# A change to a kernel

A Trainium2 kernel in raw Bass for eight cores. Each change is traced through the code before it is run; then its result is given, and at the end why.

## The inputs

From the reference program:

~~~python
kernel_name = 'mk_sandwich_d1_jaxref_1024_ed3015'
def setup_inputs(seed: int = 0):
    np.random.seed(seed)
    _w = jnp.asarray
    def _L0_attn_setup():
        import jax, jax.numpy as jnp
        import numpy as np
        B, L, C = (2, 4096, 1024)
        H, WIN = (16, 128)
        D = C // H
        key = jax.random.key(seed)
        ks = jax.random.split(key, 9)
        s = 0.02
        return {'x': jax.random.normal(ks[0], (B, L, C), jnp.float32), 'wq': jax.random.normal(ks[1], (C, C), jnp.float32) * s, 'bq': jnp.zeros((C,), jnp.float32), 'wk': jax.random.normal(ks[2], (C, C), jnp.float32) * s, 'bk': jnp.zeros((C,), jnp.float32), 'wv': jax.random.normal(ks[3], (C, C), jnp.float32) * s, 'bv': jnp.zeros((C,), jnp.float32), 'wo': jax.random.normal(ks[4], (C, C), jnp.float32) * s, 'bo': jnp.zeros((C,), jnp.float32)}
    _L0_attn_in = _L0_attn_setup()
    def _L0_ffn_setup():
        import jax, jax.numpy as jnp
        import numpy as np
        B, S, D_MODEL, D_HIDDEN = (4, 2048, 1024, 4096)
        def act_quant(x):
            scale = 127.0 / jnp.clip(jnp.max(jnp.abs(x), axis=-1, keepdims=True), 1e-05)
            return jnp.clip(jnp.round(x * scale), -128, 127) / scale
        def weight_quant(w):
            scale = 1.0 / jnp.clip(jnp.mean(jnp.abs(w)), 1e-05)
            return jnp.clip(jnp.round(w * scale), -1, 1) / scale
        def bit_linear(x, w):
            xq = x + jax.lax.stop_gradient(act_quant(x) - x)
            wq = w + jax.lax.stop_gradient(weight_quant(w) - w)
            return jnp.einsum('bsd,hd->bsh', xq, wq)
        def depthwise_conv1d(x_bcl, w, b):
            y = jax.lax.conv_general_dilated(x_bcl, w, window_strides=(1,), padding=[(1, 1)], dimension_numbers=('NCH', 'OIH', 'NCH'), feature_group_count=x_bcl.shape[1])
            return y + b[None, :, None]
        key = jax.random.key(seed)
        ks = jax.random.split(key, 5)
        lim1 = 1.0 / np.sqrt(D_MODEL)
        lim2 = 1.0 / np.sqrt(D_HIDDEN)
        limc = 1.0 / np.sqrt(3.0)
        return {'x': jax.random.normal(ks[0], (B, S, D_MODEL), dtype=jnp.float32), 'w1': jax.random.uniform(ks[1], (D_HIDDEN, D_MODEL), jnp.float32, -lim1, lim1), 'conv_w': jax.random.uniform(ks[2], (D_HIDDEN, 1, 3), jnp.float32, -limc, limc), 'conv_b': jax.random.uniform(ks[3], (D_HIDDEN,), jnp.float32, -limc, limc), 'w2': jax.random.uniform(ks[4], (D_MODEL, D_HIDDEN), jnp.float32, -lim2, lim2)}
    _L0_ffn_in = _L0_ffn_setup()
    _d = {
        "L0_attn_x": _L0_attn_in["x"],
        "L0_attn_wq": _L0_attn_in["wq"],
        "L0_attn_bq": _L0_attn_in["bq"],
        "L0_attn_wk": _L0_attn_in["wk"],
        "L0_attn_bk": _L0_attn_in["bk"],
        "L0_attn_wv": _L0_attn_in["wv"],
        "L0_attn_bv": _L0_attn_in["bv"],
        "L0_attn_wo": _L0_attn_in["wo"],
        "L0_attn_bo": _L0_attn_in["bo"],
        "L0_ffn_w1": _L0_ffn_in["w1"],
        "L0_ffn_conv_w": _L0_ffn_in["conv_w"],
        "L0_ffn_conv_b": _L0_ffn_in["conv_b"],
        "L0_ffn_w2": _L0_ffn_in["w2"],
    }
    _x0 = _d["L0_attn_x"]
    _d["L0_attn_x"] = jax.random.normal(jax.random.fold_in(jax.random.key(seed), 1), (8, 2048, 1024), dtype=_x0.dtype)
    del _x0
    return _d
~~~

## The kernel

This version passes the check below. Parts that the changes do not touch are left out, as marked.

~~~python
import contextlib
import itertools
import numpy as np
import concourse.bass as bass
import concourse.mybir as mybir
from concourse.bass_utils import run_bass_kernel_spmd
F32 = mybir.dt.float32
BF16 = mybir.dt.bfloat16
I16 = mybir.dt.int16
F8 = mybir.dt.float8e4
AF = mybir.ActivationFunctionType
ALU = mybir.AluOpType
AXX = mybir.AxisListType.X
T = 2048
D = 1024
NT = T // 128
NC = D // 128
# ... lines 18 to 20 left out
HCH = 32
TS = 256
NS = T // TS
EPS = 1e-5
def build_nc():
# ... lines 26 to 29 left out
    dx = din("x", [T, D])
    dw = {k: din(k, [D, D]) for k in ("wq", "wk", "wv", "wo")}
    dbq = din("bq", [128, NC])
    dbk = din("bk", [128, NC])
    dbv = din("bv", [1, D])
    dbo = din("bo", [1, D])
    dw1t = din("w1t", [D, DH])
    dw2t = din("w2t", [DH, D])
# ... lines 38 to 42 left out
    dout = nc.dram_tensor("out", [T, D], F32, kind="ExternalOutput").ap()
    dx2 = nc.dram_tensor("x2sp", [T, D], F32, kind="Internal").ap()
    dw1f = nc.dram_tensor("w1f8", [128, NC * DH], F8, kind="Internal").ap()
    dx3t = nc.dram_tensor("x3tsp", [NT, 128, D], BF16, kind="Internal").ap()
# ... lines 47 to 59 left out
    bqs = sb(whole, "bqs", [128, NC], F32)
    bks = sb(whole, "bks", [128, NC], F32)
# ... lines 62 to 81 left out
    PRO = [q + ofs for q in range(4) for ofs in (0, 4, 8)]
    def v_turn(t):
        return [(t - VLAG[ofs], ofs) for ofs in range(2) if 0 <= t - VLAG[ofs] < NT]
# ... lines 85 to 99 left out
    B2all = sb(b2, "B2all", [128, NT * D], BF16, "right")
    B2 = [B2all[:, t * D:(t + 1) * D] for t in range(NT)]
    B2r = B2all.ap().rearrange("p (t a h d) -> p t a h d", t=NT, a=NP, h=2)
    bwo = contextlib.ExitStack()
    wvs = sb(bwo, "wvs", [128, NC * D], BF16, "right")
    st1 = contextlib.ExitStack()
    B1all = sb(st1, "B1all", [128, NC * T], BF16)
    B1 = [B1all[:, c * T:(c + 1) * T] for c in range(NC)]
# ... lines 108 to 112 left out
    wqs = [sb(st1, f"wqs{i}", [128, NC * 128], BF16) for i in range(2)]
    wks = [sb(st1, f"wks{i}", [128, NC * 128], BF16) for i in range(2)]
    bvB = sb(st1, "bvB", [128, D], F32)
    xin = [sb(st1, f"xin_{i}", [128, D], F32) for i in range(4)]
    x1b = [sb(st1, f"x1b_{i}", [128, D], BF16) for i in range(2)]
# ... lines 118 to 180 left out
    def slot_free(e, r):
# ... lines 182 to 186 left out
        elif kind == "guard":
# ... lines 188 to 196 left out
    with nc.Block() as blk:
# ... lines 198 to 235 left out
        def _(e):
            def x_transposes(t):
                e.wait_ge(s_l1a, t + 1)
                for q in range(2):
                    if t >= 1:
                        e.wait_ge(s_tev, 2 * (t - 1) + q + 1)
                    for c in range(4 * q, 4 * q + 4):
                        ins = e.matmul(pS[q][:, (c % 4) * 128:(c % 4 + 1) * 128],
                                       x1b[t % 2][:, c * 128:(c + 1) * 128], iden[:, :],
                                       start=True, stop=True)
                    ins.then_inc(s_l1t, 1)
            def v_half(t, ofs):
                r = v_seq.index((t, ofs))
                e.wait_ge(s_tev, 2 * t + 2)
                if t == 0:
                    e.wait_ge(s_wv[ofs], 16)
                if r >= 4:
                    e.wait_ge(s_vev, r - 3)
                for ic in range(NC):
                    ins = e.matmul(pV[r % 4][:, :], B1[ic][:, t * 128:(t + 1) * 128],
                                   wvs[:, ic * D + ofs * 512:ic * D + (ofs + 1) * 512],
                                   start=(ic == 0), stop=(ic == NC - 1))
                ins.then_inc(s_vmm, 1)
            def qk_half(G, half):
# ... lines 260 to 262 left out
                if half == 0:
                    if G == 0:
                        e.wait_ge(s_wq0, 16)
                    elif G == 4:
                        e.wait_ge(s_wk0, 16)
                    elif G == 8:
                        e.wait_ge(s_wq1, 16)
                    elif G == 12:
                        e.wait_ge(s_wk1, 16)
                    elif i == 0:
                        e.wait_ge(s_wqk[p % 2], 32 * (p // 2))
                    slot_free(e, r)
                for ic in range(4 * half, 4 * half + 4):
                    ins = e.matmul(pQ[r % 2][:, :], wt[:, ic * 128:(ic + 1) * 128],
                                   B1[ic][:, (i % 4) * 512:(i % 4 + 1) * 512],
                                   start=(ic == 0), stop=(ic == NC - 1))
                if half == 1:
                    ins.then_inc(s_qk, 1)
# ... lines 281 to 311 left out
            def values(w):
# ... lines 313 to 318 left out
                for h in range(2):
                    hd = 2 * p + h
                    o = ((w % 2) * 2 + h) * 65
                    for jx in (qb - 1, qb, qb + 1):
# ... lines 323 to 328 left out
                        ins = e.matmul(pO[(w // 2) % 2][:, o:o + 65], keys, vals[:, hd * 65:hd * 65 + 65],
                                       start=(jx == qb - 1), stop=(jx == qb + 1))
                ins.then_inc(s_av, 1)
# ... lines 332 to 416 left out
        def _(e):
# ... lines 418 to 428 left out
            for ofs in range(2):
                e.dma_start(out=wvs.ap().rearrange("p (i c) -> p i c", i=NC)[:, :, ofs * 512:(ofs + 1) * 512],
                            in_=dw["wv"].rearrange("(i p) c -> p i c", p=128)[:, :, ofs * 512:(ofs + 1) * 512]
                            ).then_inc(s_wv[ofs], 16)
# ... lines 433 to 455 left out
            for i in range(2):
                e.wait_ge(s_av, 88 + 10 * i)
                e.dma_start(out=wvs.ap().rearrange("p (i c) -> p i c", i=NC)[:, 4 * i:4 * i + 4, :],
# ... lines 459 to 462 left out
        def _(e):
            nonlocal nv
            def ownwait(ins):
                nonlocal nv
                ins.then_inc(s_v, 1)
# ... lines 468 to 483 left out
            def v_evac(t, ofs):
                r = v_seq.index((t, ofs))
# ... lines 486 to 488 left out
                e.scalar_tensor_tensor(
                    out=VA[t].ap().rearrange("p (h c) -> p h c", c=65)[:, ofs * 8:(ofs + 1) * 8, 0:64],
                    in0=pV[r % 4][:, :], scalar=1.0, in1=bvB[:, ofs * 512:(ofs + 1) * 512],
# ... lines 492 to 496 left out
            def qk_max(G):
# ... lines 498 to 500 left out
                ins = e.reduce_max(qk8[p % 2][:, i:i + 1], src[p % 2][:, (i % 4) * 512:(i % 4 + 1) * 512],
                                   axis=AXX, apply_absolute_value=True)
                if i == 7:
                    ownwait(ins)
# ... lines 505 to 516 left out
            def mean_col(i):
# ... lines 518 to 521 left out
                ownwait(e.tensor_scalar(out=mwc[:, i:i + 1], in0=msum[:, :], scalar1=1.0 / (D * DH),
# ... lines 523 to 598 left out
    w1r = sb(ffnw, "w1r", [128, NC * DH], F8)
    w2r = B2all.ap().bitcast(F8)
    diag = sb(ffnw, "diag", [128, 3 * HCH * 128], BF16)
    x3w = [sb(ffnw, f"x3w_{i}", [128, NC * 260], BF16) for i in range(2)]
    xh = sb(ffnw, "xh", [128, NT * 2 * NC], BF16)
    xhr = xh.ap().rearrange("p (t k c) -> p t k c", t=NT, k=2)
    RA = 12
    Ab = [sb(ffnw, f"Ab_{i}", [128, 258], BF16) for i in range(RA)]
    Hs = sb(ffnw, "Hs", [128, HCH * TS], F32)
    apar = sb(ffnw, "apar", [128, 4 * TS], F32)
    amx = sb(ffnw, "amx", [128, TS], F32)
    borow = sb(ffnw, "borow", [2, D], BF16)
    bo2, bolo = Hs[0:2, 0:D], Hs[0:2, D:2 * D]
    bohi = Hs[0:2, 2 * D:2 * D + D // 2].bitcast(BF16)
    tm = sb(ffnw, "tm", [128, 11264], F32)
    xre = [tm[:, i * D:(i + 1) * D] for i in range(3)]
    x2f = [tm[:, 3072 + i * D:3072 + (i + 1) * D] for i in range(3)]
    xcn = [tm[:, 6144 + i * D:6144 + (i + 1) * D] for i in range(2)]
    aT = [tm[:, 8192 + i * 512:8704 + i * 512].bitcast(BF16) for i in range(2)]
# ... lines 618 to 623 left out
    t16f = [tm[:, 2048 + i * 512:2560 + i * 512].bitcast(I16) for i in range(2)]
    x2re = [tm[:, 3072 + i * D:3072 + (i + 1) * D] for i in range(2)]
    x4b = [tm[:, 5120 + i * D:5120 + (i + 1) * D] for i in range(2)]
    H2q = [wvs.ap(), tm[:, 7168:11264].bitcast(BF16)]
    wst4 = [x2re[0], x2re[1], x4b[0], x4b[1]]
    st12 = sb(ffnw, "st12", [128, 12], F32)
    agA = [sb(ffnw, f"agA_{i}", [128, 2], F32) for i in range(2)]
    veA = [sb(ffnw, f"veA_{i}", [128, 1], F32) for i in range(2)]
    rsA = [sb(ffnw, f"rsA_{i}", [128, 1], F32) for i in range(2)]
    nbA = [sb(ffnw, f"nbA_{i}", [128, 1], F32) for i in range(2)]
    agB = [sb(ffnw, f"agB_{i}", [128, 2], F32) for i in range(3)]
    veB = [sb(ffnw, f"veB_{i}", [128, 1], F32) for i in range(3)]
    rsB = [sb(ffnw, f"rsB_{i}", [128, 1], F32) for i in range(3)]
    amx1 = sb(ffnw, "amx1", [128, 1], F32)
    qsc = sb(ffnw, "qsc", [128, 1], F32)
    dqs = sb(ffnw, "dqs", [128, 1], F32)
    mh4 = sb(ffnw, "mh4", [128, 1], F32)
    ones1 = sb(ffnw, "ones1", [2, 128], BF16)
    vmx = sb(ffnw, "vmx", [128, 2], F32)
    vrc = sb(ffnw, "vrc", [128, 2], F32)
    sg = [sb(ffnw, f"sg_{i}", [128, 2], F32) for i in range(3)]
    sg2 = [sb(ffnw, f"sg2_{i}", [128, 2], F32) for i in range(3)]
    st24 = sb(ffnw, "st24", [128, 24], F32)
    ag4 = sb(ffnw, "ag4", [128, 4], F32)
    vae = sb(ffnw, "vae", [128, 2], F32)
    mhalf = sb(ffnw, "mhalf", [128, 2], F32)
    rsq = sb(ffnw, "rsq", [128, 2], F32)
    rrn = sb(ffnw, "rrn", [128, 2], F32)
    nbn = sb(ffnw, "nbn", [128, 2], F32)
    pA = [ps(ffnw, f"pA_{i}", [128, 512], F32) for i in range(3)]
    pC = ps(ffnw, "pC", [128, 512], F32)
    pM = [ps(ffnw, f"pM_{i}", [128, 512], F32) for i in range(4)]
    ptr = pA[2].ap().bitcast(BF16)
    s_x3l = sems("s_x3l", 2)
    s_w1, s_dg, s_bo = sem("s_w1"), sem("s_dg"), sem("s_bo")
    s_xre = sems("s_xre", 3)
    s_x2st = sems("s_x2st", 3)
    s_x3st = sems("s_x3st", 2)
    (s_otr, s_oev, s_pomm, s_oaggr, s_orr, s_onb, s_y, s_x2, s_x2agg, s_x2rr, s_xc, s_x3q, s_x3tr,
     s_x3ev, s_o1, s_brow, s_q16) = (sem(n) for n in (
         "s_otr", "s_oev", "s_pomm", "s_oaggr", "s_orr", "s_onb", "s_y", "s_x2", "s_x2agg", "s_x2rr",
         "s_xc", "s_x3q", "s_x3tr", "s_x3ev", "s_o1", "s_brow", "s_q16"))
    s_x2l = sems("s_x2l", 2)
    s_out = sems("s_out", 2)
    s_w2ld = sems("s_w2ld", 4)
    s_w2r, s_w2t, s_xhl = sem("s_w2r"), sem("s_w2t"), sem("s_xhl")
    (s_amm, s_aev, s_cmm, s_silu, s_amx, s_vtr, s_dgr, s_bc, s_sxB, s_hi, s_h2q, s_mm2,
     s_vae, s_rsq, s_x2n, s_x4, s_cvd) = (sem(n) for n in (
         "s_amm", "s_aev", "s_cmm", "s_silu", "s_amx", "s_vtr", "s_dgr", "s_bc", "s_sxB",
         "s_hi", "s_h2q", "s_mm2", "s_vae", "s_rsq", "s_x2n", "s_x4", "s_cvd"))
    dgv = diag.ap().rearrange("p (n q) -> p n q", q=128)
    iden9 = iden.ap().rearrange("p (a q) -> p a q", a=1).to_broadcast([128, 9, 128])
    cw3 = cws.ap().rearrange("p (n q) -> p n q", q=1).to_broadcast([128, 3 * HCH, 128])
# ... lines 677 to 683 stand in the diff
        return n < 2 * HCH or n % 2 == 0
    pe_count = list(itertools.accumulate(int(on_pe(n)) for n in range(NCK)))
    def act_order(s):
        order, todo = [], []
        for h in range(HCH):
            order.append(("A", h))
            if h >= 2 and on_pe(s * HCH + h - 2):
                order.append(("S", h - 2))
            if not on_pe(s * HCH + h):
                todo.append(h)
            if h >= 8 and h % 2 == 1 and todo:
                order.append(("S", todo.pop(0)))
        for h in (HCH - 2, HCH - 1):
            if on_pe(s * HCH + h):
                order.append(("S", h))
        return order + [("S", h) for h in todo]
# ... lines 700 to 705 stand in the diff
        else:
            e.wait_ge(s_cvd, n + 1 - pe_count[n])
    def silu_done(e, s, hs):
        e.wait_ge(s_silu, s * HCH + max(silu_at[s].index(h) for h in hs) + 1)
    def tap(k, h):
        return cws[:, 3 * h + k:3 * h + k + 1]
    def x3_dst(t):
        return x3w[t // 2].ap().rearrange("p (c n) -> p c n", n=260)[
            :, :, 2 + (t % 2) * 128:2 + (t % 2 + 1) * 128]
    with nc.Block() as blk:
        @blk.sync
        def _(e):
            def xre_load(t):
                e.dma_start(out=xre[t % 3], in_=dx[t * 128:(t + 1) * 128, :]).then_inc(s_xre[t % 3], 16)
            def w1_load(d):
                e.dma_start(out=w1r[:, d * DH:(d + 1) * DH], in_=dw1f[:, d * DH:(d + 1) * DH]
                            ).then_inc(s_w1, 16)
            def x2_store(t):
                e.wait_ge(s_x2, t + 1)
                e.dma_start(out=dx2[t * 128:(t + 1) * 128, :], in_=x2f[t % 3]).then_inc(s_x2st[t % 3], 16)
            def x3_store(t):
                e.wait_ge(s_x3ev, t + 1)
                e.dma_start(out=dx3t[t, :, :], in_=x3st[t % 2]).then_inc(s_x3st[t % 2], 16)
            def x3_load(s):
                e.wait_ge(s_amm, (s - 1) * HCH)
                for i in range(2):
                    t = 2 * s + i
                    e.wait_ge(s_x3st[t % 2], 16 * ((t - 4) // 2 + 1))
                    e.dma_start(out=x3w[s % 2].ap().rearrange("p (c n) -> p c n", n=260)[
                                    :, :, 2 + i * 128:2 + (i + 1) * 128],
                                in_=dx3t[t, :, :].rearrange("p (c n) -> p c n", n=128)
                                ).then_inc(s_x3l[s % 2], 16)
            def x2_load(sm):
                for i in range(2):
                    t = sm * 2 + i
                    if sm >= 1:
                        e.wait_ge(s_x4, 4 * sm - 2 + 2 * i)
                    e.dma_start(out=x2re[i], in_=dx2[t * 128:(t + 1) * 128, :]).then_inc(s_x2l[i], 16)
            def out_store(sm):
                for i in range(2):
                    t = sm * 2 + i
                    e.wait_ge(s_x4, 2 * t + 2)
                    e.dma_start(out=dout[t * 128:(t + 1) * 128, :], in_=x4b[i]).then_inc(s_out[i], 16)
            e.dma_start(out=bo2, in_=dbo[0:1, :].partition_broadcast(2)).then_inc(s_bo, 16)
            for t in range(3):
# ... lines 751 to 757 stand in the diff
                        xre_load(t + 3)
# ... lines 759 to 766 stand in the diff
            e.wait_ge(s_q16, NT)
            for k in range(HCH):
                if k == 18:
                    x3_load(2)
                if k >= 4:
                    e.wait_ge(s_w2r, k - 3)
                e.dma_start(out=wst4[k % 4], in_=dw2t[k * 128:(k + 1) * 128, :]).then_inc(s_w2ld[k % 4], 16)
            e.wait_ge(s_w2r, HCH)
            x2_load(0)
            for s in range(NS):
                if 1 <= s < NS - 2:
                    x3_load(s + 2)
                if s >= 1:
                    out_store(s - 1)
                    x2_load(s)
            out_store(NS - 1)
            for i in range(2):
                e.wait_ge(s_out[i], 16 * NS)
# ... lines 785 to 802 stand in the diff
                for c in range(NC):
                    ins = e.transpose(ptr[:, c * 128:(c + 1) * 128], x3q[:, c * 128:(c + 1) * 128], iden[:])
                ins.then_inc(s_x3tr, 1)
            def project(t):
                e.wait_ge(s_oev, t + 1)
                for ofs in range(2):
                    if t >= 2:
                        e.wait_ge(s_y, t - 1)
                    po = pM[2 * (t % 2) + ofs]
                    for c in range(NC):
                        e.matmul(po[:, :], aT[t % 2][:, c * 128:(c + 1) * 128],
                                 wvs[:, c * D + ofs * 512:c * D + (ofs + 1) * 512],
                                 start=(c == 0), stop=False)
                    if t == 0:
                        e.wait_ge(s_brow, 1)
                    ins = e.matmul(po[:, :], ones1[:, :], borow[:, ofs * 512:(ofs + 1) * 512],
                                   start=False, stop=True)
                ins.then_inc(s_pomm, 1)
            def a_chunk(n):
                s, h = n // HCH, n % HCH
                if n == 0:
                    e.wait_ge(s_w1, 128)
                if h == 0:
                    if s < 2:
                        e.wait_ge(s_x3ev, 2 * s + 2)
                    else:
                        e.wait_ge(s_x3l[s % 2], 32 * (s // 2))
                    e.wait_ge(s_xhl, s + 1)
                if n == HCH:
                    e.wait_ge(s_x3ev, NT)
                elif n < HCH + 3:
                    if n >= 2:
                        e.wait_ge(s_aev, n - 1 if n < HCH else n - 2)
                else:
                    e.wait_ge(s_aev, n - 2)
                for d in range(NC):
                    ins = e.matmul(pA[bank(n)][:, 0:258],
                                   w1r[:, d * DH + h * 128:d * DH + (h + 1) * 128],
                                   x3w[s % 2][:, d * 260 + 1:d * 260 + 259],
                                   start=(d == 0), stop=(d == NC - 1))
                ins.then_inc(s_amm, 1)
            def conv_chunk(n):
                sl, h = n // HCH, n % HCH
                if sl == 0:
# ... lines 847 to 858 stand in the diff
                e.wait_ge(s_amx, s + 1)
                e.transpose(pC[:, 0:128], amx[:, 0:128], idenf[:])
                e.transpose(pC[:, 128:256], amx[:, 128:256], idenf[:]).then_inc(s_vtr, 1)
            def scale_broadcast(s):
                e.wait_ge(s_dgr, s + 1)
                e.matmul(pC[:, 256:512], ones2[:, :], dgr, start=True, stop=True).then_inc(s_bc, 1)
            def mm2_chunk(sm, i, h):
                if h % 4 == 0:
                    e.wait_ge(s_h2q, sm * 8 + h // 4 + 1)
                if sm == 0 and i == 0:
                    e.wait_ge(s_w2t, h + 1)
                for ofs in range(2):
                    if h == 0 and sm >= 1:
                        e.wait_ge(s_x4, 4 * (sm - 1) + i * 2 + ofs + 1)
                    ins = e.matmul(
                        pM[i * 2 + ofs][:, :],
                        H2q[sm % 2][:, h * TS + i * 128:h * TS + (i + 1) * 128],
                        w2r[:, h * D + ofs * 512:h * D + (ofs + 1) * 512],
                        start=(h == 0), stop=(h == HCH - 1))
                if h == HCH - 1:
                    ins.then_inc(s_mm2, 1)
            def first_slice():
                a_chunk(0)
                a_chunk(1)
                for h in range(HCH):
                    if h + 2 < HCH:
                        a_chunk(h + 2)
                    conv_chunk(h)
# ... lines 887 to 901 stand in the diff
            for _ in first:
                pass
            e.wait_ge(s_y, NT)
            a_chunk(HCH)
            a_chunk(HCH + 1)
            for s in range(1, NS):
                for h in range(HCH):
                    n = s * HCH + h
                    if n + 2 < NCK:
                        a_chunk(n + 2)
                    if n == HCH:
                        scale_transposes(0)
                        scale_broadcast(0)
                    if on_pe(n):
                        conv_chunk(n)
                for i in range(2):
                    for h in range(HCH):
                        mm2_chunk(s - 1, i, h)
                        if i == 0 and h == 31:
                            scale_transposes(s)
                        if i == 1 and h == 8:
                            scale_broadcast(s)
            for i in range(2):
                for h in range(HCH):
                    mm2_chunk(NS - 1, i, h)
        @blk.scalar
        def _(e):
            def o_evac(t):
                e.wait_ge(s_otr, t + 1)
                if t >= 2:
                    e.wait_ge(s_pomm, t - 1)
                e.copy(aT[t % 2], ptr[:, :]).then_inc(s_oev, 1)
            def centre(t):
                e.wait_ge(s_x2agg, t + 1)
                if t >= 2:
                    e.wait_ge(s_q16, t - 1)
                e.activation(out=xcn[t % 2], in_=x2f[t % 3], func=AF.Identity,
                             bias=agB[t % 3][:, 0:1], scale=-1.0).then_inc(s_xc, 1)
            def project_norm(t):
                e.wait_ge(s_onb, t + 1)
                if t >= 3:
                    e.wait_ge(s_xc, t - 2)
                    e.wait_ge(s_x2st[t % 3], 16 * (t // 3))
                for ofs in range(2):
                    ins = e.activation(out=x2f[t % 3][:, ofs * 512:(ofs + 1) * 512],
                                       in_=pM[2 * (t % 2) + ofs][:, :], func=AF.Identity,
                                       bias=nbA[t % 2][:, :], scale=rsA[t % 2][:, :])
                ins.then_inc(s_y, 1)
            def x3_scale(t):
                e.wait_ge(s_q16, t + 1)
                if t >= 1:
                    e.wait_ge(s_x3tr, t)
                e.activation(out=x3q, in_=q16, func=AF.Identity, bias=0.0, scale=dqs[:, :]
                             ).then_inc(s_x3q, 1)
            def x3_evac(t):
                e.wait_ge(s_x3tr, t + 1)
                if t >= 6:
                    e.wait_ge(s_x3st[t % 2], 16 * ((t - 4) // 2))
                if t < 4:
                    e.copy(x3_dst(t), ptr.rearrange("p (c q) -> p c q", q=128))
                else:
                    e.copy(x3st[t % 2], ptr[:, :])
                e.copy(xhr[:, t, :, :], ptr.rearrange("p (c q) -> p q c", q=128)[:, 0:128:127, :]
                       ).then_inc(s_x3ev, 1)
            def a_evac(n):
                sl, h = n // HCH, n % HCH
                e.wait_ge(s_amm, n + 1)
                if n >= RA:
                    conv_done(e, n - RA)
                ins = e.copy(Ab[n % RA][:, :], pA[bank(n)][:, 0:258])
                if not on_pe(n):
                    e.wait_ge(s_hi, (sl - 1) * 8 + h // 4 + 1)
                    ins = e.activation(out=Hs[:, h * TS:(h + 1) * TS], in_=pA[bank(n)][:, 1:1 + TS],
                                       func=AF.Identity, bias=0.0, scale=tap(1, h))
                ins.then_inc(s_aev, 1)
            def silu(n):
                sl, h = n // HCH, n % HCH
                hx = Hs[:, h * TS:(h + 1) * TS]
# ... lines 980 to 986 stand in the diff
                    if kind == "A":
                        a_evac(s * HCH + h)
                    else:
                        silu(s * HCH + h)
                    yield
            first = slice_chunks(0)
            def chunks(k):
# ... lines 994 to 1006 stand in the diff
                    centre(t - 1)
                if t < NT:
# ... lines 1009 to 1016 stand in the diff
                for _ in slice_chunks(s):
                    pass
        @blk.gpsimd
        def _(e):
            def halo_cols(s):
                xw = x3w[s % 2].ap().rearrange("p (c n) -> p n c", n=260)
                e.wait_ge(s_x3ev, min(2 * s + 3, NT))
                if s >= 2:
                    e.wait_ge(s_amm, (s - 1) * HCH)
                if s == 0:
                    e.memset(xw[:, 1, :], 0.0)
                else:
                    e.tensor_copy(xw[:, 1, :], xhr[:, 2 * s - 1, 1, :])
                if s == NS - 1:
                    e.memset(xw[:, 258, :], 0.0).then_inc(s_xhl, 1)
                else:
                    e.tensor_copy(xw[:, 258, :], xhr[:, 2 * s + 2, 0, :]).then_inc(s_xhl, 1)
            def row_power(sm, i):
                e.wait_ge(s_vae, 2 * sm + i + 1)
                e.tensor_tensor(rsq[:, i:i + 1], vae[:, i:i + 1], mhalf[:, i:i + 1], ALU.pow
                                ).then_inc(s_rsq, 1)
            e.wait_ge(s_o1, 1)
            for t in range(NT + 1):
                if t < NT:
                    e.wait_ge(s_oaggr, t + 1)
                    e.tensor_tensor(rsA[t % 2][:, :], veA[t % 2][:, :], mh4[:, :], ALU.pow
                                    ).then_inc(s_orr, 1)
                if t >= 1:
                    e.wait_ge(s_x2agg, t)
                    e.tensor_tensor(rsB[(t - 1) % 3][:, :], veB[(t - 1) % 3][:, :], mh4[:, :], ALU.pow
                                    ).then_inc(s_x2rr, 1)
                if t < NT:
                    e.wait_ge(s_y, t + 1)
                    e.wait_ge(s_xre[t % 3], 16 * (t // 3 + 1))
                    e.tensor_tensor(x2f[t % 3], x2f[t % 3], xre[t % 3], ALU.add).then_inc(s_x2, 1)
                if t < 10:
                    e.tensor_tensor(dgv[:, 9 * t:9 * t + 9, :], iden9, cw3[:, 9 * t:9 * t + 9, :],
                                    ALU.mult).then_inc(s_dg, 1)
                elif t == 10:
                    e.tensor_tensor(dgv[:, 90:96, :], iden9[:, 0:6, :], cw3[:, 90:96, :],
                                    ALU.mult).then_inc(s_dg, 1)
                if t == FT - 1:
                    halo_cols(0)
                if t == FT + 2:
                    halo_cols(1)
            for s in range(NS):
                if s >= 1:
                    row_power(s - 1, 0)
                if s + 2 < NS:
                    halo_cols(s + 2)
                if s >= 1:
                    row_power(s - 1, 1)
# ... lines 1069 to 1071 left out
        def _(e):
            nonlocal nv
            def ownwait(ins):
                nonlocal nv
                ins.then_inc(s_v, 1)
                nv += 1
                e.wait_ge(s_v, nv)
            def o_stats(t):
                e.wait_ge(s_pomm, t + 1)
                e.bn_stats(st12[:, 0:6], pM[2 * (t % 2)][:, :])
                ownwait(e.bn_stats(st12[:, 6:12], pM[2 * (t % 2) + 1][:, :]))
# ... lines 1083 to 1085 left out
            def x2_stats(t):
                e.wait_ge(s_x2, t + 1)
                e.bn_stats(st12[:, 0:6], x2f[t % 3][:, 0:512])
                ownwait(e.bn_stats(st12[:, 6:12], x2f[t % 3][:, 512:1024]))
                ownwait(e.bn_aggr(agB[t % 3][:, :], st12[:, :]))
                e.tensor_scalar(out=veB[t % 3][:, :], in0=agB[t % 3][:, 1:2], scalar1=EPS, scalar2=None,
                                op0=ALU.add).then_inc(s_x2agg, 1)
# ... lines 1093 to 1096 left out
            def x3_quant(t):
                e.wait_ge(s_xc, t + 1)
                ownwait(e.reduce_max(amx1[:, :], xcn[t % 2], axis=AXX, apply_absolute_value=True))
                e.wait_ge(s_x2rr, t + 1)
                ownwait(e.tensor_scalar(out=amx1[:, :], in0=amx1[:, :], scalar1=rsB[t % 3][:, :],
                                        scalar2=1e-5, op0=ALU.mult, op1=ALU.max))
                if t >= 1:
                    e.wait_ge(s_q16, t)
                ownwait(e.reciprocal(qsc[:, :], amx1[:, :]))
                ownwait(e.tensor_scalar(out=qsc[:, :], in0=qsc[:, :], scalar1=rsB[t % 3][:, :],
                                        scalar2=127.0, op0=ALU.mult, op1=ALU.mult))
                if t >= 1:
                    e.wait_ge(s_x3q, t)
                ownwait(e.tensor_scalar(out=dqs[:, :], in0=amx1[:, :], scalar1=-1.0 / 127.0,
                                        scalar2=None, op0=ALU.mult))
                e.tensor_tensor(q16, xcn[t % 2], qsc[:, 0:1].to_broadcast([128, D]), ALU.mult
                                ).then_inc(s_q16, 1)
            def row_stats(sm, i):
                e.wait_ge(s_mm2, 2 * sm + i + 1)
                for ofs in range(2):
                    k = i * 2 + ofs
                    ins = e.bn_stats(st24[:, k * 6:(k + 1) * 6], pM[k][:, :])
                ownwait(ins)
# ... lines 1120 to 1123 left out
            def row_out(sm, i):
# ... lines 1125 to 1134 left out
                for ofs in range(2):
                    e.scalar_tensor_tensor(
                        out=x4b[i][:, ofs * 512:(ofs + 1) * 512], in0=pM[i * 2 + ofs][:, :],
                        scalar=rrn[:, i:i + 1], in1=x2re[i][:, ofs * 512:(ofs + 1) * 512],
                        op0=ALU.mult, op1=ALU.add).then_inc(s_x4, 1)
            def conv(n):
                h = n % HCH
                hx = Hs[:, h * TS:(h + 1) * TS]
                e.wait_ge(s_aev, n + 1)
                ownwait(e.scalar_tensor_tensor(out=hx, in0=Ab[n % RA][:, 0:TS], scalar=tap(0, h),
                                               in1=hx, op0=ALU.mult, op1=ALU.add))
                e.scalar_tensor_tensor(out=hx, in0=Ab[n % RA][:, 2:2 + TS], scalar=tap(2, h),
                                       in1=hx, op0=ALU.mult, op1=ALU.add).then_inc(s_cvd, 1)
            def quant_round(g):
                e.wait_ge(s_hi, g + 1)
                if g == 0:
                    e.wait_ge(s_pomm, NT)
                if g == 8:
                    e.wait_ge(s_x3ev, NT)
# ... lines 1154 to 1157 left out
                e.tensor_copy(H2q[(g // 8) % 2][:, (g % 8) * 4 * TS:(g % 8 + 1) * 4 * TS],
                              Hi[g % 3]).then_inc(s_h2q, 1)
            def quant_scale(g):
                if g >= 3:
                    e.wait_ge(s_h2q, g - 2)
                e.tensor_tensor(Hi[g % 3].rearrange("p (a q) -> p a q", q=TS)[:, :, :],
                                Hs[:, (g % 8) * 4 * TS:(g % 8 + 1) * 4 * TS].rearrange(
                                    "p (a q) -> p a q", q=TS), sxB4, ALU.mult
                                ).then_inc(s_hi, 1)
            def w2_signs():
                e.wait_ge(s_otr, NT)
                for k0 in range(0, HCH, 2):
# ... lines 1170 to 1177 left out
                    for k in (k0, k0 + 1):
                        e.wait_ge(s_w2r, k + 1)
                        e.tensor_scalar(out=w2r[:, k * D:(k + 1) * D], in0=t16f[k % 2],
                                        scalar1=1.0, scalar2=-1.0, op0=ALU.min, op1=ALU.max,
                                        saturate=False).then_inc(s_w2t, 1)
                        yield
            def absmax(s, g):
                silu_done(e, s, range(8 * g, 8 * g + 8))
                ownwait(e.reduce_max(apar[:, g * TS:(g + 1) * TS], Hpnc[:, :, 8 * g:8 * g + 8], axis=AXX,
                                     apply_absolute_value=True))
            def absmax_first3():
                ownwait(e.tensor_tensor(apar[:, 0:256], apar[:, 0:256], apar[:, 256:512], ALU.max))
                ownwait(e.tensor_tensor(apar[:, 0:256], apar[:, 0:256], apar[:, 512:768], ALU.max))
            def token_max(s):
                if s >= 1:
                    e.wait_ge(s_vtr, s)
                e.tensor_tensor(amx[:, :], apar[:, 0:256], apar[:, 768:1024], ALU.max
                                ).then_inc(s_amx, 1)
            def token_scale(s):
                e.wait_ge(s_vtr, s + 1)
                ownwait(e.reduce_max(vmx[:, :], pC.ap().rearrange("p (a q) -> p a q", q=128)[:, 0:2, :],
                                     axis=AXX))
                ownwait(e.tensor_scalar(out=vmx[:, :], in0=vmx[:, :], scalar1=1e-5, scalar2=None,
                                        op0=ALU.max))
                ownwait(e.reciprocal(vrc[:, :], vmx[:, :]))
                if s >= 1:
                    e.wait_ge(s_bc, s)
                e.tensor_scalar(out=dgr[:, 0:128], in0=idenf[:, :], scalar1=vrc[:, 0:1],
                                scalar2=127.0, op0=ALU.mult, op1=ALU.mult)
                e.tensor_scalar(out=dgr[:, 128:256], in0=idenf[:, :], scalar1=vrc[:, 1:2],
                                scalar2=127.0, op0=ALU.mult, op1=ALU.mult).then_inc(s_dgr, 1)
                ownwait(e.tensor_scalar(out=sg[s % 3][:, :], in0=vmx[:, :], scalar1=mwc[:, 1:2],
                                        scalar2=1.0 / 127.0, op0=ALU.mult, op1=ALU.mult))
                e.tensor_tensor(sg2[s % 3][:, :], sg[s % 3][:, :], sg[s % 3][:, :], ALU.mult)
                e.wait_ge(s_bc, s + 1)
                if s >= 1:
                    e.wait_ge(s_hi, 8 * s)
                e.tensor_copy(sxB, pC[:, 256:512]).then_inc(s_sxB, 1)
                e.wait_ge(s_sxB, s + 1)
            def quantise(s):
                for g in range(8 * s, 8 * s + 8):
                    quant_scale(g)
                    if g % 8 >= 1:
                        quant_round(g - 1)
                quant_round(8 * s + 7)
            e.memset(mh4[:, :], -0.5)
            e.memset(mhalf[:, :], -0.5)
            e.memset(ones1[:, :], 1.0).then_inc(s_o1, 1)
            e.wait_ge(s_bo, 16)
            ownwait(e.tensor_copy(bohi, bo2))
            ownwait(e.tensor_tensor(bolo, bo2, bohi, ALU.subtract))
            ownwait(e.tensor_scalar(out=bo2, in0=bohi, scalar1=idenf[0:2, 0:1], scalar2=None,
                                    op0=ALU.mult))
            e.scalar_tensor_tensor(out=borow[:, :], in0=bolo, scalar=idenf[0:2, 1:2], in1=bo2,
                                   op0=ALU.mult, op1=ALU.add).then_inc(s_brow, 1)
            for t in range(NT + 2):
                if t < NT:
                    o_stats(t)
                if 1 <= t <= NT:
                    x2_stats(t - 1)
                if t < NT:
                    o_bias(t)
                if t >= 2:
                    x3_quant(t - 2)
                if t == FT + 4:
                    absmax(0, 0)
                if t == FT + 7:
                    absmax(0, 1)
                if t == FT + 10:
                    absmax(0, 2)
            absmax_first3()
            absmax(0, 3)
            token_max(0)
            token_scale(0)
            quantise(0)
            signs = w2_signs()
            for s in range(1, NS):
                convs = [s * HCH + h for h in range(HCH) if not on_pe(s * HCH + h)]
                if s >= 2:
                    row_stats(s - 2, 1)
                for k, n in enumerate(convs):
                    conv(n)
                    if k == 5:
                        row_out(s - 2, 1)
                    if n % HCH == 15:
                        absmax(s, 0)
                    if n % HCH == 23:
                        absmax(s, 1)
                if convs:
                    absmax(s, 2)
                else:
                    for g in range(3):
                        for _ in range((28, 20, 16)[g]):
                            next(signs, None)
                        absmax(s, g)
                absmax_first3()
                absmax(s, 3)
                token_max(s)
                row_stats(s - 1, 0)
                token_scale(s)
                quantise(s)
                row_out(s - 1, 0)
            row_stats(NS - 2, 1)
            row_out(NS - 2, 1)
            for i in range(2):
                row_stats(NS - 1, i)
                row_out(NS - 1, i)
    ffnw.close()
    bwo.close()
    b2.close()
    whole.close()
    return nc
_NC_CACHE = {}
def _get_nc():
    key = "nc"
    if key not in _NC_CACHE:
        _NC_CACHE[key] = build_nc()
    return _NC_CACHE[key]
def kernel(L0_attn_x, L0_attn_wq, L0_attn_bq, L0_attn_wk, L0_attn_bk,
           L0_attn_wv, L0_attn_bv, L0_attn_wo, L0_attn_bo,
# ... lines 1298 to 1301 left out
    pairs = lambda a: np.ascontiguousarray(
        a.reshape(NC, 128, H // 2, 128).transpose(2, 1, 0, 3).reshape(D, D))
    wq, wk, wv, wo = pairs(f32(L0_attn_wq)), pairs(f32(L0_attn_wk)), f32(L0_attn_wv), f32(L0_attn_wo)
    bq = np.ascontiguousarray(f32(L0_attn_bq).reshape(NC, 128).T)
    bk = np.ascontiguousarray(f32(L0_attn_bk).reshape(NC, 128).T)
    bv = f32(L0_attn_bv).reshape(1, D)
    bo = f32(L0_attn_bo).reshape(1, D)
# ... lines 1309 to 1329 left out
~~~

## The check

Each version is built for the chip and then run in the instruction-level simulator with its race detector on. The run must end, and the outputs must be finite and agree with the reference within bounds. A version can fail by a data race, a semaphore race, a deadlock, NaN or inf, wrong values, a read of memory that it has not written, or a refusal by the build. The simulator fills memory that was never written with NaN and refuses most reads of bytes that still belong to an earlier tile. The race detector takes semaphore waits and drains, with what follows from them, as order. Queue order serves between TensorE's matmuls and transposes, except in the row-tile case below; on another engine it does not order a compute instruction's write after an earlier compute instruction's read, whatever the distance. It also counts as data races, when nothing orders them, two engines on one PSUM bank and 32-partition quadrant, reads included; two matmuls from different row tiles of one tiling mode into one bank and quadrant; and two Pool instructions in which different Q7 cores both read or both write the same 16 partitions, the cores being counted from each operand's start partition. A wait on an engine's compute instruction covers its earlier compute instructions. Most reads of SBUF or PSUM bytes last written under another tensor's name are refused, padding included.

## Change 1, to the kernel above

~~~diff
--- before.py
+++ after.py
@@ -677,7 +677,7 @@
     Hpnc = Hs.ap().rearrange("p (c n) -> p n c", c=HCH)
     NCK = NS * HCH
     sxB4 = sxB.rearrange("p (a q) -> p a q", a=1).to_broadcast([128, 4, TS])
-    FT = 6
+    FT = 7
     def dg(k, c):
         return diag[:, (c * 3 + k) * 128:(c * 3 + k + 1) * 128]
     def on_pe(n):
@@ -700,6 +700,9 @@
     silu_at = [[h for k, h in act_order(s) if k == "S"] for s in range(NS)]
     def bank(n):
         return n % 2 if n < HCH else n % 3
+    def half_c(n):
+        i = (pe_count[n] - 1) % 2
+        return pC[:, i * TS:(i + 1) * TS]
     def conv_done(e, n):
         if on_pe(n):
             e.wait_ge(s_cmm, pe_count[n])
@@ -751,7 +754,7 @@
                 xre_load(t)
             w1_load(0)
             w1_load(1)
-            for t in range(NT + 3):
+            for t in range(NT + 4):
                 if t < NT:
                     x2_store(t)
                     if t + 3 < NT:
@@ -759,8 +762,8 @@
                 if 2 * t + 2 < 8:
                     w1_load(2 * t + 2)
                     w1_load(2 * t + 3)
-                if t - 3 >= 4:
-                    x3_store(t - 3)
+                if t - 4 >= 4:
+                    x3_store(t - 4)
             for i in range(3):
                 e.wait_ge(s_x2st[i], 16 * ((NT - i + 2) // 3))
             e.wait_ge(s_xc, NT)
@@ -785,18 +788,18 @@
         @blk.tensor
         def _(e):
             def o_transpose(t):
-                if 1 <= t < 5:
+                if 1 <= t < 6:
                     e.wait_ge(s_oev, t)
-                elif t >= 5:
-                    e.wait_ge(s_x3ev, t - 4)
+                elif t >= 6:
+                    e.wait_ge(s_x3ev, t - 5)
                 for c in range(NC):
                     ins = e.transpose(ptr[:, c * 128:(c + 1) * 128],
                                       B2[t][:, c * 128:(c + 1) * 128], iden[:])
                 ins.then_inc(s_otr, 1)
             def x3_transpose(t):
                 e.wait_ge(s_x3q, t + 1)
-                if t + 4 < NT:
-                    e.wait_ge(s_oev, t + 5)
+                if t + 5 < NT:
+                    e.wait_ge(s_oev, t + 6)
                 else:
                     e.wait_ge(s_oev, NT)
                     e.wait_ge(s_x3ev, t)
@@ -847,12 +850,12 @@
                     e.wait_ge(s_dg, h // 3 + 1)
                 e.wait_ge(s_aev, n + 1)
                 before = [c for c in range(h) if on_pe(sl * HCH + c)]
-                if before:
-                    silu_done(e, sl, before[-1:])
+                if len(before) >= 2:
+                    silu_done(e, sl, before[-2:-1])
                 elif sl >= 1:
                     e.wait_ge(s_sxB, sl)
                 for k in range(3):
-                    ins = e.matmul(pC[:, 0:TS], dg(k, h),
+                    ins = e.matmul(half_c(n), dg(k, h),
                                    Ab[n % RA][:, k:k + TS], start=(k == 0), stop=(k == 2))
                 ins.then_inc(s_cmm, 1)
             def scale_transposes(s):
@@ -887,15 +890,15 @@
                     yield
             first = first_slice()
             o_transpose(0)
-            for t in range(NT + 3):
+            for t in range(NT + 4):
+                if t + 1 < NT:
+                    o_transpose(t + 1)
                 if t < NT:
                     project(t)
-                if t + 1 < NT:
-                    o_transpose(t + 1)
                 if t >= FT:
                     next(first, None)
-                if t >= 3:
-                    x3_transpose(t - 3)
+                if t >= 4:
+                    x3_transpose(t - 4)
                 if t >= FT:
                     next(first, None)
                     next(first, None)
@@ -980,7 +983,7 @@
                 conv_done(e, n)
                 if on_pe(n) and sl >= 1:
                     e.wait_ge(s_hi, (sl - 1) * 8 + h // 4 + 1)
-                e.activation(out=hx, in_=pC[:, 0:TS] if on_pe(n) else hx, func=AF.Silu,
+                e.activation(out=hx, in_=half_c(n) if on_pe(n) else hx, func=AF.Silu,
                              bias=cbs[:, h:h + 1], scale=mwc[:, 0:1]).then_inc(s_silu, 1)
             def slice_chunks(s):
                 for kind, h in act_order(s):
@@ -994,13 +997,15 @@
                 for _ in range(2 * k):
                     next(first, None)
             o_evac(0)
-            for t in range(NT + 3):
+            for t in range(NT + 4):
                 if t + 1 < NT:
                     o_evac(t + 1)
                 if t >= FT:
                     chunks(1)
-                if t >= 3:
-                    x3_evac(t - 3)
+                if t >= 4:
+                    x3_evac(t - 4)
+                if 3 <= t < NT + 3:
+                    x3_scale(t - 3)
                 if t >= FT:
                     chunks(1)
                 if 1 <= t <= NT:
@@ -1009,8 +1014,6 @@
                     project_norm(t)
                 if t >= FT:
                     chunks(1)
-                if 2 <= t < NT + 2:
-                    x3_scale(t - 2)
             for _ in first:
                 pass
             for s in range(1, NS):
~~~

### Trace

1. Hunks in the diff's order.
 - `FT = 7`: the first FFN slice, the halos and the early absmax passes start one trip later.
 - `half_c(n)`: a column half of `pC`, 0:256 or 256:512, by parity of `pe_count[n] - 1`.
 - Sync: `range(NT + 4)`, and `x3_store(t - 4)` when t >= 8.
 - `o_transpose`: `s_oev` wait for t < 6, then `s_x3ev >= t - 5`; `x3_transpose` waits `s_oev >= t + 6`. Both write `ptr` (`pA[2]`).
 - `conv_chunk`: waits for the silu two PE chunks back; writes `half_c(n)`.
 - PE loop: 20 trips, `o_transpose(t + 1)` ahead of `project(t)`, `x3_transpose(t - 4)`.
 - `silu` reads `half_c(n)`.
 - ACT loop: 20 trips, `x3_evac(t - 4)`, and `x3_scale(t - 3)` moved forward.

2. Do the new lags cover all tiles? Sync stores 4..15 on trips 8..19. `x3_transpose` and `x3_evac` run on trips 4..19 for tiles 0..15. `3 <= t < NT + 3` gives `x3_scale` tiles 0..15. Every count is complete.

3. Is `ptr` handed over correctly? Trip 3 issues `o_transpose(4)`, and trip 4 issues `o_transpose(5)` after `s_oev >= 5`, then `x3_transpose(0)` after `s_oev >= 6`. Trip 5: `o_transpose(6)` waits `s_x3ev >= 1`, which `x3_evac(0)` gives on ACT trip 4. Trip 14: `o_transpose(15)` waits `s_x3ev >= 10`, and `x3_transpose(10)` waits `s_oev >= 16`. Trip 15: `x3_transpose(11)` takes the else branch, `s_oev >= 16` and `s_x3ev >= 11`. Each overwrite follows the evacuation of the previous contents.

4. Can these waits form a cycle before trip 7? On ACT trip t, `o_evac(t + 1)` needs `s_otr >= t + 2`, now issued first in PE trip t, and `s_pomm >= t` from PE trip t-1. `project(t)` needs `s_oev >= t + 1` (ACT trip t-1) and `s_y >= t - 1` (ACT trip t-2). `x3_transpose(t - 4)` needs `s_x3q >= t - 3`, from `x3_scale(t - 4)` on ACT trip t-1. `x3_scale(t - 3)` needs `s_q16 >= t - 2`, produced on DVE trip t-1, and `s_x3tr >= t - 3`, from PE trip t. DVE's `x3_quant(t - 2)` waits `s_x3q >= t - 2`, from ACT trip t, but it stands after `o_bias(t)`, so `project_norm(t)` is not held by it. No cycle on the printed lines; the bodies of `o_bias` and parts of `o_stats` are left out.

5. The start of slice 0. `halo_cols(0)` on Pool trip 6 waits `s_x3ev >= 3`; `x3_evac(2)` runs on ACT trip 6. `halo_cols(1)` on trip 9 waits 5, given on ACT trip 8. On PE trip 7 the first `next` issues `a_chunk(0)`, `a_chunk(1)`, then `a_chunk(2)`, which needs `s_aev >= 1`. ACT trip 7 does `o_evac(8)` (its transpose is already issued) and then A0, A1 before `x3_evac(3)`, so PE proceeds. From trip 7 to 19 PE has 39 advances for 32 convs. DVE's `absmax(0, 2)` is at t = 17, the last trip of `range(NT + 2)`, so it still runs. S23 is in the 25th ACT pair, on trip 15. This closes.

6. `x3st` reuse: `x3_evac(6)` on ACT trip 10 waits `16 * ((6 - 4) // 2)` = 16 on slot 0, met by the store of tile 4 on sync trip 8. `q16` and `x3q` keep their `s_x3q` and `s_x3tr` waits.

7. The halves of `pC`. `pC = ps(ffnw, "pC", [128, 512], F32)` is 512 × 4 = 2048 bytes per partition. The Trainium skill's PSUM page gives 2 KiB per bank, so both halves lie in one bank, and the conv output covers all four quadrants. Chunk 0 has `pe_count[0]` = 1, so i = 0, columns 0:256; chunk 1 has columns 256:512. The byte ranges are disjoint but the bank is common.

8. Question: is `conv_chunk(1)`'s matmul ordered against `silu(0)`'s read? For n = 1, `before` = [0], length 1, and sl = 0, so neither branch waits. Its remaining waits are `s_dg >= 1` and `s_aev >= 2` (A1). ACT order is A0, A1, A2, S0, so A1 precedes S0 and says nothing of S0's end. In the other direction, `silu(0)` waits `s_cmm >= pe_count[0]` = 1, which conv 0 alone meets. A2 waits `s_amm >= 3`, from `a_chunk(2)`, issued before conv 0.

9. Could the trip structure order them indirectly? Between conv 0 and conv 1, PE issues `x3_transpose(3)`, waiting `s_x3q >= 4` from ACT trip 6, and `a_chunk(3)`, waiting `s_aev >= 2`. Both precede S0 on ACT. S0 follows `x3_evac(3)`, `x3_scale(4)` and A2; these wait `s_x3tr >= 4`, `s_q16 >= 5` and `s_amm >= 3`. `x3_transpose(3)` stands before conv 1 on PE. No printed edge carries conv 1's completion to S0, nor S0's to conv 1.

10. Middle trip, h = 10: `before[-2:-1]` is [8], so conv 10 waits S8. `silu(9)` waits `s_cmm >= 10` and follows A11, whose `a_chunk(11)` PE issued before conv 9. Conv 10 and S9 are again free to run together. In slice 2, `on_pe` takes even n; conv of h = 10 waits S of h = 6, while S of h = 8 may still read. The fault recurs throughout.

11. The same page says that TensorE writing while ScalarE reads one bank × quadrant raises `PSUM_COLLISION`, also for disjoint columns. The removed `before[-1:]` wait was the one that kept the previous silu's read ahead of the next conv. The check counts this as a data race.

12. Remaining places. Half reuse is safe in bytes: chunk n waits for the silu of the chunk two back. Each `start=True` clears the bank's bits, but conv groups are issued whole, so none is open. In slice 1, n = 32 and n = 33 both wait `s_sxB >= 1`, after the scale data in `pC` was read. `silu` and `conv_chunk` use the same `half_c(n)`.

13. Weighing: the lag changes and `ptr` rotation close, with no deadlock found before trip 7. The unordered pair conv 1 and silu 0 is present on every schedule of the waits, first met on trip 7 and repeated after. The forecast is a PSUM bank conflict in `pC` between TensorE and ScalarE.

Verdict before the run: it fails with a data race (chance of passing: 4 in 100).

### Result

The version failed with a data race.

~~~text
PsumBankConflict: PSUM bank conflict (core 0): Activation READ(pC) and the earlier PE WRITE(pC) both use PSUM bank 3, partitions 0-31, and nothing orders them: the earlier instruction is PE instruction #2472 and engine Activation is only synchronized with PE instructions through #2461.
Prior Instruction I-5810 :  PE Matmult out=[dt.float32@pC_set+256:[[512, 128], [1, 256]]] in=[dt.bfloat16@Ab_1_set+2:[[258, 128], [1, 256]], dt.bfloat16@diag_set+640:[[12288, 128], [1, 128]]] start_tensor_calc=False stop_tensor_calc=True tile_size=(128, 128) tile_position=(0, 0)  update:S[s_cmm]++1
Current Instruction I-10627 : ACT Activation out=[dt.float32@Hs_set:[[8192, 128], [1, 256]]] in=[dt.float32@pC_set:[[512, 128], [1, 256]], dt.float32@cbs_set:[[32, 128], [1, 1]], dt.float32@mwc_set:[[2, 128], [1, 1]], 0] func=ActivationFunctionType.Silu  update:S[s_silu]++1
~~~

## Trying a fix

Step 8 found it. The PE write at `pC_set+256`, with `Ab_1` and `diag_set+640` (5 × 128, tap 2 of chunk 1), is conv 1; the ACT read of `pC`, written to `Hs` offset 0, is `silu(0)`. ACT is synchronized only through PE #2461, before #2472.

~~~diff
--- before.py
+++ after.py
@@ -851,6 +851,6 @@
                 e.wait_ge(s_aev, n + 1)
                 before = [c for c in range(h) if on_pe(sl * HCH + c)]
-                if len(before) >= 2:
-                    silu_done(e, sl, before[-2:-1])
+                if before:
+                    silu_done(e, sl, before[-1:])
                 elif sl >= 1:
                     e.wait_ge(s_sxB, sl)
~~~

Each PE conv again waits for the preceding PE silu, so no `pC` write can meet that read; both halves and the longer lags stay. The risk is a cycle: on trip 7 conv 1 needs S0, which follows `x3_evac(3)`, `x3_scale(4)` and A2, all fed by earlier PE work. Conv 2 needs S1 after `project_norm(7)`, whose `project(7)` is already issued. Later trips match pair for pair. A hidden fault in left-out lines remains possible. Chance of passing: 91 in 100.

The patched version passed the check.

The run confirms that the restored `before[-1:]` wait clears the report and that the loop with the longer lags ends; the patched version was not run on a chip. It is a cure and keeps `half_c` and the lags, but gives up the overlap of a conv with the preceding silu. "Each PE conv again waits for the preceding PE silu" is too wide: chunk 0 waits for none, and the first conv of a later slice waits for `s_sxB`.

## Why change 1 failed

The deciding rule is that two engines need an order between their accesses to one PSUM bank × quadrant, whatever the columns; it comes from the Trainium skill's page "PSUM — Partial Sum Buffer". Before the change `before[-1:]` supplied that order inside a slice, and `s_sxB` at the start of a later one. A chip would be harmed where the accesses overlap: the page reports `PSUM_COLLISION` and mostly wrong read data, at disjoint columns too.

The trace in hindsight. Steps 7, 8 and 11 decided it, and they hold. The message settles step 9's doubt: no indirect edge carried conv 1's completion to ACT. Step 10's recurrence at h = 10 was not run by itself; the restored wait covers it too. Step 4 left `o_bias` and parts of `o_stats` unseen; the pass of the patched version, which keeps the lags and the `ptr` rotation, shows that the loop finishes under the check with them. No second fault appeared.

To carry over. When a PSUM tile is split into column halves so that two engines can use one half each, as TensorE writes one and ScalarE reads the other here, add up the bytes per bank first: halves of one 2 KiB bank in the same quadrant still need an order between the two engines' accesses, reads included.
